# A change to a kernel

A Trainium2 kernel in raw Bass. Each change is traced through the code before it is run; then its result is given, and at the end why.

## The inputs

The reference program's inputs, by name, type and shape:

~~~text
x: float32 [128, 128, 384]
adj: float32 [128, 128, 128]
L0_gnn_Wl: float32 [2, 384, 384]
L0_gnn_bl: float32 [2, 384]
L0_gnn_Ws: float32 [2, 384, 384]
L0_gnn_bs: float32 [2, 384]
L0_gnn_Wr: float32 [2, 384, 384]
L0_gnn_br: float32 [2, 384]
L0_gnn_ln_w: float32 [2, 384]
L0_gnn_ln_b: float32 [2, 384]
L0_ffn_enc_w: float32 [384, 64]
L0_ffn_enc_b: float32 [64]
L0_ffn_sw_w: float32 [64, 8]
L0_ffn_sw_b: float32 [8]
L0_ffn_w1: float32 [8, 384, 64]
L0_ffn_b1: float32 [8, 64]
L0_ffn_w2: float32 [8, 64, 384]
L0_ffn_b2: float32 [8, 384]
~~~

## The kernel

This version passes the check below. Parts that the changes do not touch are left out, as marked.

~~~python
from contextlib import ExitStack
import numpy as np
import concourse.bass as bass
from concourse import mybir
F32 = mybir.dt.float32
F32R = mybir.dt.float32r
I32 = mybir.dt.int32
U32 = mybir.dt.uint32
ALU = mybir.AluOpType
ACT = mybir.ActivationFunctionType
AX_X = mybir.AxisListType.X
P = 128
# ... lines 13 to 18 left out
def build(nc, x, adj, Wl, bl, Ws, bs, Wr, br, ln_w, ln_b,
          enc_w, enc_b, sw_w, sw_b, w1, b1, w2, b2, out):
    B, S, D = x.shape
    L = Wl.shape[0]
    C = D // P
    E, _, R = w1.shape
    TOKENS = B * S
# ... lines 26 to 32 left out
    BATCH = 4
    RING = 8
    FRONT, ROUNDER = TILE, float(1 << 23)
    assert S == P and D == C * P and C == 3 and L == 2 and 2 * R == P and B % RING == 0 and CAP % P == 0
# ... lines 37 to 39 left out
    with ctx:
# ... lines 41 to 47 left out
        bank = [ctx.enter_context(nc.psum_tensor(f"bank{k}", [P, 512], F32)) for k in range(8)]
# ... lines 49 to 70 left out
        ends_done, tiles_ready = sem("ends_done"), sem("tiles_ready")
        gnn_ctx = ExitStack()
        with gnn_ctx:
# ... lines 74 to 108 left out
            rows = sb("rows", [P, RING, WORDS], F32, gnn_ctx)
# ... lines 110 to 125 left out
            ones = sb("ones", [P, P], F32, gnn_ctx)
            earlier = sb("earlier", [P, P], F32, gnn_ctx)
# ... lines 128 to 138 left out
            one_hot = sb("one_hot", [P, BATCH, E], F32, gnn_ctx)
            counts = ring_sb(2, "counts", [P, BATCH + 1, E])
# ... lines 141 to 146 left out
            for name, shape in (("bases", [P, E]), ("held", [P, E]), ("rough", [P, E]), ("rounded", [P, E]),
                                ("tiles_of", [P, E]), ("lower", [P, E, E]), ("lower_tiles", [P, E, E]),
                                ("tiles_upto", [P, E]), ("behind", [P, E]), ("skipped", [P, E]), ("skip", [P, 1]),
                                ("expert", [P, 1]), ("expert_at_most", [P, 1]), ("experts", [P, E + 1]),
                                ("ends", [P, E + 1]), ("own_end", [P, E + 1]), ("end", [P, 1]), ("number", [P, 1]),
                                ("straight", [P, 1]), ("twice", [P, 1]), ("twice_wide", [P, P]), ("position", [P, T]), ("in_expert", [P, 1]), ("in_buckets", [P, 1]), ("row", [P, 1])):
                per_tile[name] = sb(f"per_tile_{name}", shape, F32, gnn_ctx)
            x_loaded = [sem(f"x_loaded{k}") for k in range(2)]
            xres_loaded = sem("xres_loaded")
            adj_loaded = [sem(f"adj_loaded{k}") for k in range(ADJS)]
            x1_bn_done, x1_stats_done, x1_eps_added, x1_rstd_done, x1_scale_ready = map(sem, (
                "x1_bn_done", "x1_stats_done", "x1_eps_added", "x1_rstd_done", "x1_scale_ready"))
            x1T_done, x1T_copied, logits_done, rows_taken, logits_turned, logits_read = map(sem, (
                "x1T_done", "x1T_copied", "logits_done", "rows_taken", "logits_turned", "logits_read"))
            picks_built = sem("picks_built")
            neg_ready, lowest_done, below_ready, odds_ready, odds_sum_done, prob_ready = map(sem, (
                "neg_ready", "lowest_done", "below_ready", "odds_ready", "odds_sum_done", "prob_ready"))
            key_done, best_done, one_hot_ready = map(sem, ("key_done", "best_done", "one_hot_ready"))
            carried, first_added, second_added, third_added, counts_ready = map(sem, (
                "carried", "first_added", "second_added", "third_added", "counts_ready"))
            places_done, placed_done, dest_done, ids_done, ids_moved, dest_ready = map(sem, (
                "places_done", "placed_done", "dest_done", "ids_done", "ids_moved", "dest_ready"))
            table, table_done, table_turned = map(sem, ("table", "table_done", "table_turned"))
            bias_loaded = sem("bias_loaded")
            ln1_bn_done, ln1_stats_done = sem("ln1_bn_done"), sem("ln1_stats_done")
            ln1_eps_added, ln1_rstd_done, ln1_scale_ready = sem("ln1_eps_added"), sem("ln1_rstd_done"), sem("ln1_scale_ready")
            h0_ready = sem("h0_ready")
            hT_done, hThi_ready, hTlo_ready = map(sem, ("hT_done", "hThi_ready", "hTlo_ready"))
            own_done, max_done, negmax_ready, exp_done = map(sem, ("own_done", "max_done", "negmax_ready", "exp_done"))
            delta_ready, own_ready, deltaT_done, deltaThi_ready, deltaTlo_ready = map(sem, (
                "delta_ready", "own_ready", "deltaT_done", "deltaThi_ready", "deltaTlo_ready"))
            uphi_ready, downhi_ready, uplo_ready, downlo_ready = map(sem, (
                "uphi_ready", "downhi_ready", "uplo_ready", "downlo_ready"))
            denom_done, denomsq_done = map(sem, ("denom_done", "denomsq_done"))
            opened = sem("opened")
            selfseed_ready, leftseed_ready, rightseed_ready = map(sem, ("selfseed_ready", "leftseed_ready", "rightseed_ready"))
            left_done, right_done, ctx_done = map(sem, ("left_done", "right_done", "ctx_done"))
            seed_cleared = sem("seed_cleared")
            selfterm_ready, lefthi_ready, leftlo_ready, righthi_ready, rightlo_ready = map(sem, (
                "selfterm_ready", "lefthi_ready", "leftlo_ready", "righthi_ready", "rightlo_ready"))
            bn_done, stats_done, eps_added, scale_ready, centred, tail_done, relu_done = map(sem, (
                "bn_done", "stats_done", "eps_added", "scale_ready", "centred", "tail_done", "relu_done"))
            x1_ready = sem("x1_ready")
            hT_bank, turned_bank, score_bank = bank[0], bank[1], bank[7]
            left_bank, right_bank, own_bank = bank[2], bank[3], bank[4]
            ctx_banks = (bank[5], bank[6])
            setup_bank = bank[1]
            EXPO, TURNED = slice(P, 2 * P), slice(0, P)
            SLOT = (slice(0, P), slice(P + D, P + D + P))
            WINDOW = (slice(0, P + D), slice(P, P + D + P))
            SCORES = (slice(0, P), slice(D, P + D))
            SELF = (slice(P, P + D), slice(0, D))
            TURNED_X1, TURNED_X1_LAST = slice(2 * P, 4 * P), slice(3 * P, 4 * P)
            PART = P // BATCH
# ... lines 201 to 207 stand in the diff
            route_parts = setup_bank[:, C * P:C * P + (C + 1) * E]
            weight_banks = (bank[4], bank[5], bank[6])
            LAG = 2
            UNITS = L * B
            FIRST, LAST = LAG + 1 + 3 * RING, B - 2 - ADJS
            assert RING % ADJS == 0 and FIRST % 2 == 1
            TURN_LAG, LOGIT_LAG, CHOICE_LAG, PLACE_LAG, SCATTER_LAG = LAG + 2, LAG + 3, LAG + 4, LAG + 5, LAG + 6
            def place(s, l):
                if l == 0:
                    return s if isinstance(s, int) and s < LAG else s * 2 - LAG
                return s + B if isinstance(s, int) and s + LAG >= B else s * 2 + (LAG + 1)
            def known(s, l, key):
                return None if isinstance(s, int) and not 0 <= s < B else (s, l, key)
            def around(i, key, half):
                if half == 0:
                    return (known(i, 0, key), known(i - 1 - LAG, 1, key - 1 - LAG) or known(i - 1, 0, key - 1),
                            known(i - LAG, 1, key - LAG) or known(i + 1, 0, key + 1))
                return (known(i - LAG, 1, key - LAG), known(i, 0, key) or known(i - 1 - LAG, 1, key - 1 - LAG),
                        known(i + 1, 0, key + 1) or known(i + 1 - LAG, 1, key + 1 - LAG))
            def second(i, key, half):
                if isinstance(i, int) and i < LAG:
                    return known(i + 1 - LAG, 1, key + 1 - LAG) or known(i + 2, 0, key + 2)
                if half == 0:
                    return known(i + 1, 0, key + 1) or known(i + 1 - LAG, 1, key + 1 - LAG)
                return (known(i + 1 - LAG, 1, key + 1 - LAG) if known(i + 1, 0, key + 1)
                        else known(i + 2 - LAG, 1, key + 2 - LAG))
            def slots(i, key):
                for half in range(2):
                    u, w, v = around(i, key, half)
                    if u or (isinstance(i, int) and i == B + LAG and half == 0):
                        yield half, u, w, v, second(i, key, half) if u else None
                    else:
                        yield half, None, None, None, None
            def number(u, half):
                n = place(u[0], u[1])
                return n, n % 2 if isinstance(n, int) else half
            def later(n):
                return not isinstance(n, int) or n > 0
            def steps(eng, step):
                for i in range(0, B + SCATTER_LAG):
                    step(i, i)
            def sample(i, key, lag):
                return None if isinstance(i, int) and not 0 <= i - lag < B else (i - lag, (key - lag) % RING)
            def batch_end(i, key, lag):
                s = sample(i, key, lag)
                return s if s and s[1] % BATCH == BATCH - 1 else None
            def leaving(i, key, half):
                for back in range(2):
                    end = batch_end(i, key, SCATTER_LAG + back)
                    if end and isinstance(end[0], int) and end[0] == B - 1:
# ... lines 258 to 261 left out
            def passed(i):
                return min(UNITS, UNITS - (B + LAG - i)) if isinstance(i, int) and i >= B else 0
# ... lines 264 to 278 left out
            with nc.Block() as block:
# ... lines 280 to 339 left out
                def _(pe):
                    def turn_h(v, n):
# ... lines 342 to 349 left out
                        for c in range(C):
                            last = pe.transpose(hT_bank[:, c * P:(c + 1) * P], rows[:, c * P:(c + 1) * P], ident[:])
                        last.then_inc(hT_done, 1)
                    def project(o, l, m, k):
                        for c in range(C):
                            hi, lo = own_hi[:, l, c, SLOT[k]], own_lo[:, l, c, SLOT[k]]
                            pe.matmul(o, hi, w_hi(l, m, c), start=False, stop=False, skip_group_check=True)
                            pe.matmul(o, hi, w_lo(l, m, c), start=False, stop=False, skip_group_check=True)
                            last = pe.matmul(o, lo, w_hi(l, m, c), start=False, stop=(c == C - 1), skip_group_check=True)
                        return last
                    def own_products(u, n, k):
# ... lines 361 to 364 left out
                        for c in range(C):
                            hi, lo = own_hi[:, l, c, SLOT[k]], own_lo[:, l, c, SLOT[k]]
                            own_w_hi, own_w_lo = own_hi[:, l, c, WINDOW[k]], own_lo[:, l, c, WINDOW[k]]
                            pe.matmul(own_bank[:], hi, own_w_hi, start=False, stop=False, skip_group_check=True)
                            pe.matmul(own_bank[:], hi, own_w_lo, start=False, stop=False, skip_group_check=True)
                            last = pe.matmul(own_bank[:], lo, own_w_hi, start=False, stop=(c == C - 1), skip_group_check=True)
                        last.then_inc(own_done, 1)
                    def project_left(u, n, k):
                        pe.wait_ge(leftseed_ready, n + 1)
                        project(left_bank[:, 0:D], u[1], 0, k).then_inc(left_done, 1)
# ... lines 375 to 384 left out
                    def aggregate(n, k):
                        o = ctx_banks[k][:, 0:D]
                        pe.wait_ge(selfterm_ready, n + 1)
                        pe.wait_ge(leftlo_ready, n + 1)
                        up_hi, up_lo = deltaT_hi[:, 0:P], deltaT_lo[:, 0:P]
                        down_hi, down_lo = deltaT_hi[:, P:2 * P], deltaT_lo[:, P:2 * P]
                        pe.wait_ge(uphi_ready, n + 1)
                        pe.matmul(o, up_hi, left_hi[:], start=False, stop=False, skip_group_check=True)
                        pe.matmul(o, up_hi, left_lo[:], start=False, stop=False, skip_group_check=True)
                        pe.wait_ge(rightlo_ready, n + 1)
                        pe.wait_ge(downhi_ready, n + 1)
                        pe.matmul(o, down_hi, right_hi[:], start=False, stop=False, skip_group_check=True)
                        pe.matmul(o, down_hi, right_lo[:], start=False, stop=False, skip_group_check=True)
                        pe.wait_ge(uplo_ready, n + 1)
                        pe.matmul(o, up_lo, left_hi[:], start=False, stop=False, skip_group_check=True)
                        pe.wait_ge(downlo_ready, n + 1)
                        pe.matmul(o, down_lo, right_hi[:], start=False, stop=True, skip_group_check=True
                                  ).then_inc(ctx_done, 1)
                    def turn_x1_first(s, k, n):
                        pe.wait_ge(x1_ready, s + 1)
                        pe.wait_ge(deltaTlo_ready, n)
                        if later(s):
                            pe.wait_ge(x1T_copied, s)
                        for c in range(2):
                            pe.transpose(turned_bank[:, (2 + c) * P:(3 + c) * P], rows[:, k, c * P:(c + 1) * P], ident[:])
                    def turn_x1_last(s, k, n):
                        pe.wait_ge(hThi_ready, n)
                        if after(s, 1) and k % BATCH == 0:
                            pe.wait_ge(rows_taken, s)
                        pe.transpose(hT_bank[:, TURNED_X1_LAST], rows[:, k, 2 * P:3 * P], ident[:]).then_inc(x1T_done, 1)
                    def score_bank_free(n, u):
                        if u or n == UNITS:
                            pe.wait_ge(delta_ready, n + 1 if u else n)
                        else:
                            pe.wait_ge(exp_done, n + 1)
                    def logits(s, k, n):
                        pe.wait_ge(route_made, 1)
                        pe.wait_ge(hThi_ready, n)
                        for c in range(C):
                            for t in range(BATCH):
                                last = pe.matmul(logit_rows_of[t * PART:(t + 1) * PART, :], route_w[:, c, :],
                                                 x1T[:, t, c * P:(c + 1) * P],
                                                 start=(c == 0), stop=(c == C - 1), skip_group_check=True)
                        last.then_inc(logits_done, BATCH)
                    def turn_logits(s, k, n):
                        pe.wait_ge(rows_taken, s + 1)
                        pe.wait_ge(picks_built, 2)
                        pe.wait_ge(deltaTlo_ready, n)
                        if after(s, 1):
                            pe.wait_ge(logits_read, s + 1 - BATCH)
                        pe.matmul(logits_of, logit_rows[:], row_picks[:].rearrange("p t e -> p (t e)"),
# ... lines 436 to 443 stand in the diff
                        pe.matmul(places_of, earlier[:], one_hot[:].rearrange("p t e -> p (t e)"), start=True, stop=False)
                        pe.matmul(places_of, ones[:], side[:, 0:BATCH, :].rearrange("p t e -> p (t e)"),
                                  start=False, stop=True).then_inc(places_done, BATCH)
                    def make_router():
                        pe.wait_ge(const_in, 16 * CONST_LOADS)
                        for c in range(C):
                            last = pe.transpose(setup_bank[0:R, c * P:(c + 1) * P], enc_in[:, c, :], ident[:])
                        last.then_inc(encT_done, 1)
                        pe.wait_ge(encT_made, 1)
                        pe.wait_ge(encb_made, 1)
                        for c in range(C):
                            pe.matmul(route_parts[:, c * E:(c + 1) * E], encT[:, c, :], sw_in[:], start=True, stop=True)
                        pe.matmul(route_parts[:, C * E:(C + 1) * E], encb_wide[:], sw_in[:],
                                  start=True, stop=True).then_inc(route_done, 1)
                    def turn_weights(l):
                        pe.wait_ge(wt_in[l], 16 * 3)
                        for m in range(3):
                            for dc in range(C):
                                n = (l * 3 + m) * C + dc
                                if n >= 3:
                                    pe.wait_ge(wT_lo_made, n - 2)
                                for oc in range(C):
                                    last = pe.transpose(weight_banks[n % 3][:, oc * P:(oc + 1) * P],
                                                        stage[:, m, l, oc, dc * P:(dc + 1) * P], ident[:])
                                last.then_inc(wT_done, 1)
                    def open_banks():
                        pe.wait_ge(wT_lo_made, 3 * C * L)
                        pe.wait_ge(wT_hi_made, 3 * C * L)
                        pe.wait_ge(ident_r_made, 1)
                        for b in (left_bank, right_bank, own_bank, *ctx_banks):
                            pe.matmul(b[:, 0:D], ident_r[:], wT_hi[:, 0, 0, 0, :], start=True, stop=True)
                        pe.matmul(own_bank[:, D:D + P], ident_r[:], wT_hi[:, 0, 0, 0, 0:P], start=False, stop=True,
                                  skip_group_check=True).then_inc(opened, 1)
                    def step(i, key):
                        for half, u, _, v, t in slots(i, key):
                            n = passed(i)
                            if u:
                                n, odd = number(u, half)
                                project_left(u, n, odd)
                                project_right(u, n, odd)
                            turning = half == 1 and sample(i, key, TURN_LAG)
                            routed = half == 0 and sample(i, key, LOGIT_LAG)
                            counted = half == 1 and batch_end(i, key, PLACE_LAG)
                            scored = half == 1 and batch_end(i, key, LOGIT_LAG)
                            if routed:
# ... lines 489 to 498 stand in the diff
                                turn_delta(n)
                            if turning:
                                turn_x1_last(*turning, n + 2 if t else UNITS)
                            if t:
                                turn_h(t, n + 2)
                            if v:
                                own_products(v, n + 1, 1 - odd)
                            if u:
                                aggregate(n, odd)
                            if u and isinstance(i, int) and i == 0:
                                make_router()
                    assert C == 3
                    pe.wait_ge(ident_made, 1)
                    turn_h((0, 0, 0), 0)
                    for l in range(L):
                        turn_weights(l)
                    open_banks()
# ... lines 516 to 525 stand in the diff
                                 ).then_inc(table_turned, 1)
                    pe.wait_ge(table_done, 3)
                    pe.matmul(twice_of, per_tile["twice_wide"][0:TILES, :], ident[0:TILES, 0:TILES], start=True, stop=True
                              ).then_inc(table_turned, 1)
                @block.scalar
                def _(act):
                    def exponentials(n, odd):
                        act.wait_ge(negmax_ready, n + 1)
                        if later(n):
                            act.wait_ge(delta_ready, n)
                        act.activation(score_bank[:, EXPO], own_bank[:, SCORES[odd]], ACT.Exp, bias=neg_max[odd][:, 0:1],
                                       scale=float(D) ** -0.5, accum_out=exp_sum[odd][:, 0:1]).then_inc(exp_done, 1)
                    def seed_left(u, n):
                        if later(n):
                            act.wait_ge(leftlo_ready, n)
                            act.wait_ge(lefthi_ready, n)
                        act.copy(left_bank[:, 0:D], bias_rep[0][:, u[1], :]).then_inc(leftseed_ready, 1)
                    def seed_right(u, n):
                        if later(n):
                            act.wait_ge(rightlo_ready, n)
                            act.wait_ge(righthi_ready, n)
                        act.copy(right_bank[:, 0:D], bias_rep[1][:, u[1], :]).then_inc(rightseed_ready, 1)
                    def seed_own(u, n, k):
                        if later(n):
                            act.wait_ge(exp_done, n)
                            act.wait_ge(selfterm_ready, n)
                        else:
                            act.wait_ge(seed_cleared, 2)
                        act.copy(own_bank[:], own_seed[:, u[1], WINDOW[k]]).then_inc(selfseed_ready, 1)
                    def self_term(n, odd):
                        act.wait_ge(own_done, n + 1)
                        act.wait_ge(own_ready, n + 1)
                        if not isinstance(n, int) or n > 1:
                            act.wait_ge(tail_done, n - 1)
                        act.activation(ctx_banks[odd][:, 0:D], own_bank[:, SELF[odd]], ACT.Copy,
                                       scale=sum_own[odd][:, 0:1]).then_inc(selfterm_ready, 1)
                    def normalise_x(s, k):
                        act.wait_ge(ln1_scale_ready, s + 1)
                        if later(s):
                            act.wait_ge(hT_done, place(s - 1, 0) + 1)
                        act.activation(h0[:], x_in[k][:], ACT.Identity, bias=ln1_shift[:, 0:1],
                                       scale=ln1_scale[:, 0:1]).then_inc(h0_ready, 1)
                    def high_left(n):
                        act.wait_ge(left_done, n + 1)
                        if later(n):
                            act.wait_ge(ctx_done, n)
                        act.copy(left_hi[:], left_bank[:, 0:D]).then_inc(lefthi_ready, 1)
                    def high_right(n):
                        act.wait_ge(right_done, n + 1)
# ... lines 575 to 683 left out
                def _(dve):
# ... lines 685 to 701 left out
                    def masked_sums(u, n, odd):
# ... lines 703 to 710 left out
                        dve.tensor_tensor_reduce(delta[:], score_bank[:, EXPO], adj_in[key % ADJS][:], 1.0, 0.0,
# ... lines 712 to 748 left out
                    def low_left(n):
                        dve.wait_ge(lefthi_ready, n + 1)
                        dve.tensor_tensor(left_lo[:], left_bank[:, 0:D], left_hi[:].bitcast(F32), ALU.subtract
# ... lines 752 to 775 left out
                    def x1_stats(s, k):
# ... lines 777 to 781 left out
                        if later(s):
                            dve.wait_ge(x1_scale_ready, s)
                        dve.nop(nofuse=True)
                        dve.bn_aggr(x1_mv[:], x1_bn[:]).then_inc(x1_stats_done, 1)
                    def read_logits(s, k):
# ... lines 787 to 791 left out
                        dve.tensor_tensor(neg_logits[:], logits_of.rearrange("p (t e) -> p t e", e=E),
                                          rows[:, first:first + BATCH, SCALE].unsqueeze(2).broadcast_to([P, BATCH, E]),
                                          ALU.mult).then_inc(logits_read, BATCH)
                        dve.wait_ge(logits_read, s + 1)
                        dve.tensor_tensor(neg_logits[:], neg_logits[:],
                                          route_nb[:].unsqueeze(1).broadcast_to([P, BATCH, E]), ALU.add
                                          ).then_inc(neg_ready, BATCH)
                    def compare_logits(s):
# ... lines 800 to 805 left out
                        dve.tensor_tensor(below[:], neg_logits[:], lowest[:].unsqueeze(2).broadcast_to([P, BATCH, E]),
                                          ALU.subtract).then_inc(below_ready, BATCH)
                    def weigh(s, k):
# ... lines 809 to 812 left out
                        if after(s, 1):
                            dve.wait_ge(one_hot_ready, s + 1 - BATCH)
                        dve.scalar_tensor_tensor(key_of[:], below[:], 0.0,
                                                 rank[:].unsqueeze(1).broadcast_to([P, BATCH, E]),
# ... lines 817 to 819 left out
                    def choose(s):
# ... lines 821 to 823 left out
                        if after(s, 1):
                            dve.wait_ge(dest_done, s + 1 - BATCH)
                            dve.wait_ge(counts_ready, s + 1 - BATCH)
                        dve.tensor_tensor(one_hot[:], key_of[:], best[:].unsqueeze(2).broadcast_to([P, BATCH, E]),
                                          ALU.is_equal).then_inc(one_hot_ready, BATCH)
                    def read_places(s):
                        dve.wait_ge(places_done, s + 1)
                        if after(s, 1):
                            dve.wait_ge(dest_done, s + 1 - BATCH)
                        dve.tensor_tensor(placed[:], places_of.rearrange("p (t e) -> p t e", e=E), one_hot[:], ALU.mult
                                          ).then_inc(placed_done, BATCH)
# ... lines 835 to 842 left out
                    def destinations(s, k):
                        first = k - (BATCH - 1)
                        dve.wait_ge(ids_done, s + 1)
                        dve.wait_ge(placed_done, s + 1)
# ... lines 847 to 861 left out
                    def tile_table():
                        o = {name: t[0:TILES] for name, t in per_tile.items()}
                        dve.wait_ge(ends_done, 1)
                        dve.wait_ge(route_consts_made, 1)
                        dve.tensor_tensor(o["held"], ends_of[0:TILES, :], o["bases"], ALU.subtract).then_inc(table, 1)
                        dve.tensor_copy(o["ends"][:, 0:E], ends_of[0:TILES, :]).then_inc(table, 1)
# ... lines 868 to 875 left out
                        dve.tensor_tensor(o["lower_tiles"], o["lower"],
                                          o["tiles_of"].unsqueeze(1).broadcast_to([TILES, E, E]), ALU.mult
# ... lines 878 to 881 left out
                        dve.tensor_scalar(o["behind"], o["tiles_upto"], o["number"][:, 0:1], None, ALU.is_le
                                          ).then_inc(table, 1)
                        dve.wait_ge(table, 8)
                        dve.tensor_reduce(o["expert"], o["behind"], AX_X, ALU.add).then_inc(table, 1)
                        dve.tensor_tensor_reduce(o["skipped"], o["behind"], o["tiles_of"], 1.0, 0.0, ALU.mult, ALU.add,
# ... lines 887 to 913 left out
                        dve.tensor_scalar(o["twice_wide"], ones[0:TILES, :], o["twice"][:, 0:1], None, ALU.mult
# ... lines 915 to 919 left out
                    def constants():
# ... lines 921 to 928 left out
                        dve.memset(ones[:], 1.0).then_inc(filled, 1)
                        for e in range(E):
                            dve.memset(counts[1][:, BATCH, e:e + 1], float((e * CAP + FRONT) // P)).then_inc(filled, 1)
# ... lines 932 to 951 left out
                    def step(i, key):
                        for half, u, w, v, _ in slots(i, key):
# ... lines 954 to 957 left out
                            chosen = half == 1 and batch_end(i, key, CHOICE_LAG)
# ... lines 959 to 1000 left out
                            if chosen:
                                choose(chosen[0])
# ... lines 1003 to 1014 left out
                    def first_steps(i, key):
                        step(i, key)
                        if isinstance(i, int) and i == 0:
                            dve.wait_ge(filled, 1)
                            dve.wait_ge(const_in, 16 * CONST_LOADS)
                            dve.tensor_scalar(encb_wide[:], ones[0:R, :], encb_col[:, 0:1], None, ALU.mult
                                              ).then_inc(encb_made, 1)
                            centre_encoder()
                            router()
                    steps(dve, first_steps)
                    tile_table()
                @block.gpsimd
                def _(pool):
                    def split_hT(n, odd, l):
                        pool.wait_ge(hThi_ready, n + 1)
                        if not isinstance(n, int) or n > 1:
                            pool.wait_ge(right_done, n - 1)
                        pool.tensor_tensor(own_lo[:, l, :, SLOT[odd]], hT[:].rearrange("p (c t) -> p c t", c=C),
                                           own_hi[:, l, :, SLOT[odd]].bitcast(F32), ALU.subtract).then_inc(hTlo_ready, 1)
                    def x1_scale(s, k):
                        pool.wait_ge(x1_stats_done, s + 1)
                        if later(s):
                            pool.wait_ge(x1_rstd_done, s)
                        pool.nop(nofuse=True)
                        pool.tensor_scalar(x1_t[:], x1_mv[:, 1:2], LN_INPUT_EPS, None, ALU.add).then_inc(x1_eps_added, 1)
                        pool.wait_ge(x1_eps_added, s + 1)
                        pool.tensor_tensor(rows[:, k, SCALE:SCALE + 1], x1_t[:], minus_half[:, 0:1], ALU.pow
                                           ).then_inc(x1_rstd_done, 1)
                        pool.wait_ge(x1_rstd_done, s + 1)
                        pool.nop(nofuse=True)
                        pool.tensor_scalar(rows[:, k, SHIFT:SHIFT + 1], x1_mv[:, 0:1], rows[:, k, SCALE:SCALE + 1], -1.0,
                                           ALU.mult, ALU.mult).then_inc(x1_scale_ready, 1)
                    def count(s, k):
                        now = counts[k // BATCH]
                        carry = counts[1 - k // BATCH][:, BATCH, :]
                        pool.wait_ge(one_hot_ready, s + 1)
                        if after(s, 1):
                            pool.wait_ge(counts_ready, s + 1 - BATCH)
                        else:
                            pool.wait_ge(filled, 1 + E)
                        if after(s, 2):
                            pool.wait_ge(places_done, s + 1 - 2 * BATCH)
                        pool.tensor_copy(now[:, 0, :], carry).then_inc(carried, BATCH)
                        pool.tensor_tensor(now[:, 1:5, :], one_hot[:], carry.unsqueeze(1).broadcast_to([P, BATCH, E]),
                                           ALU.add).then_inc(first_added, BATCH)
                        pool.wait_ge(first_added, s + 1)
                        pool.tensor_tensor(now[:, 2:5, :], now[:, 2:5, :], one_hot[:, 0:3, :], ALU.add
                                           ).then_inc(second_added, BATCH)
                        pool.wait_ge(second_added, s + 1)
                        pool.tensor_tensor(now[:, 3:5, :], now[:, 3:5, :], one_hot[:, 0:2, :], ALU.add
                                           ).then_inc(third_added, BATCH)
                        pool.wait_ge(third_added, s + 1)
                        pool.tensor_tensor(now[:, 4:5, :], now[:, 4:5, :], one_hot[:, 0:1, :], ALU.add
                                           ).then_inc(counts_ready, BATCH)
                    def scatter(s, slot):
                        pool.wait_ge(dest_ready, s + 1)
                        pool.nop(nofuse=True)
                        pool.indirect_dma_start(
                            buckets, bass.IndirectOffsetOnAxis(ap=dest_words[:, slot:slot + 1].bitcast(U32), axis=0),
                            rows[:, slot, :], None
                        ).then_inc(scattered[slot], 16)
                    def cut_high(n):
                        pool.wait_ge(deltaThi_ready, n + 1)
                        if later(n):
                            pool.wait_ge(ctx_done, n)
                        pool.nop(nofuse=True)
                        pool.affine_select(out=deltaT_hi[:, 0:P], in_=turned_hi[:], compare_op=ALU.is_gt, fill=0.0,
                                           base=0, pattern=[[-1, P]], channel_multiplier=1).then_inc(uphi_ready, 1)
                        pool.affine_select(out=deltaT_hi[:, P:2 * P], in_=turned_hi[:], compare_op=ALU.is_gt, fill=0.0,
                                           base=0, pattern=[[1, P]], channel_multiplier=-1).then_inc(downhi_ready, 1)
                    def cut_low(n):
                        pool.wait_ge(deltaTlo_ready, n + 1)
                        pool.nop(nofuse=True)
                        pool.affine_select(out=deltaT_lo[:, 0:P], in_=turned_lo[:], compare_op=ALU.is_gt, fill=0.0,
                                           base=0, pattern=[[-1, P]], channel_multiplier=1).then_inc(uplo_ready, 1)
                        pool.affine_select(out=deltaT_lo[:, P:2 * P], in_=turned_lo[:], compare_op=ALU.is_gt, fill=0.0,
                                           base=0, pattern=[[1, P]], channel_multiplier=-1).then_inc(downlo_ready, 1)
                    def square_denominator(n, odd):
                        pool.wait_ge(denom_done, n + 1)
                        if not isinstance(n, int) or n > 1:
                            pool.wait_ge(eps_added, n - 1)
                        pool.nop(nofuse=True)
                        pool.tensor_scalar(denom_sq[odd][:], denom[odd][:], denom[odd][:, 0:1], LN_LAYER_EPS,
                                           ALU.mult, ALU.mult).then_inc(denomsq_done, 1)
                    def layer_scale(n, odd):
                        pool.wait_ge(stats_done, n + 1)
                        pool.wait_ge(denomsq_done, n + 1)
                        pool.tensor_tensor(var_e[odd][:], mv[odd][:, 1:2], denom_sq[odd][:], ALU.add
                                           ).then_inc(eps_added, 1)
                        pool.wait_ge(eps_added, n + 1)
                        if not isinstance(n, int) or n > 1:
                            pool.wait_ge(tail_done, n - 1)
                        pool.tensor_tensor(out_scale[odd][:], var_e[odd][:], minus_half[:, 0:1], ALU.pow
                                           ).then_inc(scale_ready, 1)
                    def x_scale(s):
                        pool.wait_ge(ln1_stats_done, s + 1)
                        if later(s):
                            pool.wait_ge(h0_ready, s)
                        pool.nop(nofuse=True)
                        pool.tensor_scalar(ln1_t[:], ln1_mv[:, 1:2], LN_INPUT_EPS, None, ALU.add
                                           ).then_inc(ln1_eps_added, 1)
                        pool.wait_ge(ln1_eps_added, s + 1)
                        pool.tensor_tensor(ln1_scale[:], ln1_t[:], minus_half[:, 0:1], ALU.pow
                                           ).then_inc(ln1_rstd_done, 1)
                        pool.wait_ge(ln1_rstd_done, s + 1)
                        pool.nop(nofuse=True)
                        pool.tensor_scalar(ln1_shift[:], ln1_mv[:, 0:1], ln1_scale[:, 0:1], -1.0,
                                           ALU.mult, ALU.mult).then_inc(ln1_scale_ready, 1)
                    def step(i, key):
                        for half, u, w, _, t in slots(i, key):
                            if half == 0 and isinstance(i, int) and i < LAG:
                                x_scale(i + 2)
                            if w:
                                layer_scale(*number(w, 1 - half))
                            if u:
                                n, odd = number(u, half)
# ... lines 1131 to 1137 stand in the diff
                            if u:
                                cut_high(n)
                                cut_low(n)
                            if half == 0 and known(i + 2, 0, key + 2) and not (isinstance(i, int) and i < LAG):
                                x_scale(i + 2)
                            if measured:
                                x1_scale(*measured)
                            if t:
                                split_hT(n + 2, odd, t[1])
                    pool.memset(minus_half[:], -0.5)
                    pool.memset(ident[:], 0.0).then_inc(zeroed, 1)
                    pool.wait_ge(zeroed, 1)
                    pool.nop(nofuse=True)
                    pool.affine_select(out=ident[:], in_=ident[:], compare_op=ALU.not_equal, fill=1.0,
                                       base=0, pattern=[[-1, P]], channel_multiplier=1).then_inc(ident_made, 1)
                    x_scale(0)
                    split_hT(0, 0, 0)
                    x_scale(1)
                    split_hT(1, 1, 0)
                    for e in range(E):
                        pool.memset(rank[:, e:e + 1], float(E - e))
                    pool.memset(row_picks[:], 0.0).then_inc(picks_built, 1)
                    pool.wait_ge(picks_built, 1)
                    pool.nop(nofuse=True)
                    pool.affine_select(out=row_picks[:], in_=row_picks[:], compare_op=ALU.not_equal, fill=1.0,
                                       base=0, pattern=[[-PART, BATCH], [-1, E]], channel_multiplier=1
                                       ).then_inc(picks_built, 1)
                    pool.wait_ge(filled, 1)
                    pool.affine_select(out=earlier[:], in_=ones[:], compare_op=ALU.is_gt, fill=0.0,
                                       base=0, pattern=[[1, P]], channel_multiplier=-1)
                    pool.iota(ids[:], pattern=[[P, BATCH]], base=0, channel_multiplier=1,
                              allow_small_or_imprecise_dtypes=True).then_inc(ids_made, 1)
                    pool.wait_ge(pads_cleared, 1)
                    pool.iota(pads[:].bitcast(I32)[:, :, ID], pattern=[[1, T]], base=TOKENS, channel_multiplier=T
                              ).then_inc(pads_made, 1)
                    for name, pattern, base, by_partition in (
                            ("bases", [[CAP, E]], FRONT, 0), ("experts", [[1, E + 1]], 0, 0), ("number", [[1, 1]], 0, 1),
                            ("straight", [[1, 1]], FRONT, TILE), ("lower", [[1, E], [-1, E]], 0, 0), ("position", [[1, T]], 0, T)):
                        pool.iota(per_tile[name][:], pattern=pattern, base=base, channel_multiplier=by_partition,
                                  allow_small_or_imprecise_dtypes=True).then_inc(row_consts, 1)
                    pool.wait_ge(row_consts, 6)
                    pool.nop(nofuse=True)
                    pool.tensor_scalar(per_tile["lower"][:], per_tile["lower"][:], 0.0, None, ALU.is_ge
                                       ).then_inc(route_consts_made, 1)
                    steps(pool, step)
        ffn_ctx = ExitStack()
        with ffn_ctx:
            def ring_sb(n, name, shape, dt=F32):
# ... lines 1186 to 1222 left out
            with nc.Block() as block:
                @block.sync
                def _(sp):
# ... lines 1226 to 1233 left out
                    for k in range(RING):
                        sp.wait_ge(scattered[k], 16 * (B // RING))
# ... lines 1236 to 1242 left out
                def _(pe):
                    def turn(j, k):
# ... lines 1245 to 1250 left out
                        for c in range(C):
                            o = first[:, c * TILE:(c + 1) * TILE] if c < 2 else last_bank[:, 0:TILE]
                            for t in range(T):
                                last = pe.transpose(o[:, t * P:(t + 1) * P],
                                                    n2_rows[k % 2][:, t, c * P:(c + 1) * P], ident[:])
                        last.then_inc(turned, 1)
                    def hidden(j, k):
# ... lines 1258 to 1263 left out
                        for c in range(C):
                            last = pe.matmul(o, w1_pick[k % 2][:, c, :, :].rearrange("p h r -> p (h r)"),
                                             n2T[k % 2][:, c, :], start=(c == 0), stop=(c == C - 1))
                        last.then_inc(hidden_done, 1)
# ... lines 1268 to 1290 left out
                def _(act):
# ... lines 1292 to 1298 left out
                    def pick_w1(j, k):
# ... lines 1300 to 1302 left out
                        act.copy(w1_pick[k % 2][:], w1_all[:, e, :, :].unsqueeze(2).broadcast_to([P, C, 2, R])
# ... lines 1304 to 1431 left out
~~~

## The check

Each version is built for the chip and then run in the instruction-level simulator with its race detector on. The run must end, and the outputs must be finite and agree with the reference within bounds. A version can fail by a data race, a semaphore race, a deadlock, NaN or inf, wrong values, a read of memory that it has not written, or a refusal by the build. The simulator fills memory that was never written with NaN and refuses most reads of bytes that still belong to an earlier tile. The race detector takes semaphore waits and drains, with what follows from them, as order. Queue order serves between TensorE's matmuls and transposes, except in the row-tile case below; on another engine it does not order a compute instruction's write after an earlier compute instruction's read, whatever the distance. It also counts as data races, when nothing orders them, two engines on one PSUM bank and 32-partition quadrant, reads included; two matmuls from different row tiles of one tiling mode into one bank and quadrant; and two Pool instructions in which different Q7 cores both read or both write the same 16 partitions, the cores being counted from each operand's start partition. A wait on an engine's compute instruction covers its earlier compute instructions. Most reads of SBUF or PSUM bytes last written under another tensor's name are refused, padding included.

## Change 1, to the kernel above

~~~diff
--- before.py
+++ after.py
@@ -201,7 +201,7 @@
             logit_rows_of = hT_bank[:, TURNED_X1_LAST]
             logits_of = turned_bank[:, P:P + BATCH * E]
             places_of = score_bank[:, 2 * P + BATCH * E:2 * P + 2 * BATCH * E]
-            ends_of = score_bank[:, 2 * P + 2 * BATCH * E:2 * P + 2 * BATCH * E + E]
+            ends_of = left_bank[:, 0:E]
             rows_of = score_bank[0:1, 2 * P + 3 * BATCH * E:2 * P + 3 * BATCH * E + TILES]
             experts_of = score_bank[0:1, 2 * P + 3 * BATCH * E + TILES:2 * P + 3 * BATCH * E + 2 * TILES]
             twice_of = hT_bank[:, 0:TILES]
@@ -436,8 +436,27 @@
                                   start=True, stop=True).then_inc(logits_turned, BATCH)
                     def places(s, k, n, u):
                         score_bank_free(n, u)
+                        pe.wait_ge(one_hot_ready, s + 1)
+                        if s == B - 1:
+                            pe.wait_ge(counts_ready, s + 1 - BATCH)
+                            pe.wait_ge(placed_done, s + 1 - BATCH)
+                            carry = counts[1 - k // BATCH][:, BATCH, :]
+                            pe.matmul(places_of, earlier[:], one_hot[:].rearrange("p t e -> p (t e)"),
+                                      start=True, stop=False, skip_group_check=True)
+                            pe.matmul(places_of.rearrange("p (t e) -> p t e", e=E), ones[:],
+                                      carry.unsqueeze(1).broadcast_to([P, BATCH, E]),
+                                      start=False, stop=False, skip_group_check=True)
+                            for behind in range(1, BATCH):
+                                last = pe.matmul(places_of[:, behind * E:BATCH * E], ones[:],
+                                                 one_hot[:, 0:BATCH - behind, :].rearrange("p t e -> p (t e)"),
+                                                 start=False, stop=(behind == BATCH - 1), skip_group_check=True)
+                            last.then_inc(places_done, BATCH)
+                            pe.matmul(ends_of, ones[:], carry, start=True, stop=False)
+                            for t in range(BATCH):
+                                last = pe.matmul(ends_of, ones[:], one_hot[:, t, :], start=False, stop=(t == BATCH - 1))
+                            last.then_inc(ends_done, 1)
+                            return
                         pe.wait_ge(counts_ready, s + 1)
-                        pe.wait_ge(one_hot_ready, s + 1)
                         if after(s, 1):
                             pe.wait_ge(placed_done, s + 1 - BATCH)
                         side = counts[k // BATCH]
@@ -489,10 +508,10 @@
                                 pe.wait_ge(x1T_copied, routed[0] + 1)
                                 if routed[1] % BATCH == BATCH - 1:
                                     logits(*routed, n + 2 if t else UNITS)
+                            if turning:
+                                turn_x1_first(*turning, n)
                             if counted:
                                 places(*counted, n, u)
-                            if turning:
-                                turn_x1_first(*turning, n)
                             if scored:
                                 turn_logits(*scored, n)
                             if u:
@@ -516,10 +535,6 @@
                     turn_h((1, 0, 1), 1)
                     own_products((0, 0, 0), 0, 0)
                     steps(pe, step)
-                    pe.wait_ge(counts_ready, B)
-                    pe.wait_ge(placed_done, B)
-                    pe.matmul(ends_of, ones[:], counts[(B // BATCH - 1) % 2][:, BATCH, :], start=True, stop=True
-                              ).then_inc(ends_done, 1)
                     pe.wait_ge(table_done, 2)
                     pe.transpose(rows_of, per_tile["row"][0:TILES, :], ident[0:TILES, 0:TILES])
                     pe.transpose(experts_of, per_tile["expert_at_most"][0:TILES, :], ident[0:TILES, 0:TILES]
@@ -1131,7 +1146,7 @@
                                 square_denominator(n, odd)
                             measured = half == 1 and sample(i, key, TURN_LAG)
                             chosen = half == 0 and batch_end(i, key, PLACE_LAG)
-                            if chosen:
+                            if chosen and chosen[0] != B - 1:
                                 count(*chosen)
                             for s, k, slot in leaving(i, key, half):
                                 scatter(s, slot)
~~~

### Trace

1. Hunks in order.
 - `ends_of` moves from `score_bank` (bank[7]) to `left_bank[:, 0:E]` (bank[2]).
 - `places` gains a branch for `s == B - 1`: `one_hot_ready`, `counts_ready` and `placed_done` waits, five matmuls into `places_of`, five into `ends_of`, increments of `places_done` and `ends_done`, then `return`. The `one_hot_ready` wait moves ahead of `counts_ready`.
 - PE `step`: `turn_x1_first` now precedes `places`.
 - PE tail: the `counts_ready` B wait, the `placed_done` B wait and the `ends_of` matmul go.
 - Pool `step`: `count` is skipped for sample B-1.

2. When the branch runs. `PLACE_LAG` is LAG+5 = 7 and `counted` needs half 1, so s = B-1 comes at i = B+6. `steps` runs i to B+SCATTER_LAG-1 = B+7, so it is reached once. B is a multiple of 8, so k = 7, k // BATCH = 1 and `carry` is `counts[0][:, 4, :]`. That slot was written by `count` for the batch ending at B-5 (k = 3). B is at least 8, so that batch exists.

3. Are the values equal? Old `count`: now[1:5] = one_hot[0:4] + carry, then now[2:5] += one_hot[0:3], now[3:5] += one_hot[0:2], now[4] += one_hot[0]. Hence now[t] = carry + sum of one_hot[j], j < t. New `places_of`: `earlier` times one_hot, `ones` times carry in all four blocks, then for behind = 1, 2, 3 the columns behind*E to 4E gain one_hot[0:4-behind]. Block 0 gets carry; block 1 gets one_hot[0]; block 2 gets one_hot[1] and [0]; block 3 gets [2], [1], [0]. This matches. `ends_of` gets carry plus all four one-hots, which is the old now[4]. The seed (e*CAP+FRONT)/P is the per-partition carry, as before.

4. Written bits. The first `places_of` matmul has `start=True` over all BATCH*E columns and all partitions, so the bits of those columns become set; the later `start=False` matmuls add, including those on column subsets. The PSUM page of the Trainium skill gives this rule: bits clear over the bank, then add where set. For `ends_of` the first matmul again starts the group. It clears bank[2]'s bits, and `project` relies on set bits there. Does a projection follow? The last layer-1 unit is sample B-1 at i = B+1, half 1, five steps earlier, so none does.

5. Operands. `carry.unsqueeze(1).broadcast_to([P, BATCH, E])` is a moving operand with a zero step in a free dimension; its partitions come from dim 0. The output view is [P, 4, E], contiguous. All are F32 and start on partition 0. The `places_of` group's `stop=True` covers only the last E columns, but each of those matmuls carries `skip_group_check=True`, and `stop` has no effect on the hardware. The `ends_of` group starts and stops on the same region.

6. Is `left_bank` free of readers at i = B+6? Its readers are `high_left` on ACT (`lefthi_ready`) and `low_left` on DVE, which waits `lefthi_ready` n+1 and signals `leftlo_ready`. PE's `aggregate` for the final unit waits `leftlo_ready` UNITS, which carries the ACT read with it. The ACT `seed_left` precedes both through `leftseed_ready` and the projection. Both engines are finished with bank[2] before PE writes it.

7. Reads of new inputs. `one_hot` for B-1 is ready through `one_hot_ready` B; `carry` through `counts_ready` B-4, which Pool raises on its last addition. No later `choose` or `count` overwrites either, as B-1 is the last sample. `earlier` and `ones` were already ordered by the first `places`, which waits `counts_ready` behind Pool's constants. Rewriting `places_of` is held by `placed_done` B-4, and `score_bank_free` at n = UNITS waits `delta_ready` UNITS.

8. Who needed the removed count? Printed waits on `counts_ready` are in `choose` (at most B-4), `count` itself and `places` (B-4 for the last). The final value is now B-4, and every printed wait is met. Whether an omitted line waits for B is not visible.

9. Removed `placed_done` B. PE could then write `rows_of` in bank[7] while DVE still reads `places_of` of B-1. PE first waits `table_done` 2. DVE issues `tile_table` after all `steps`, including `read_places(B-1)`; the increments of `table_done` stand in omitted lines, evidently of that table. A wait on them covers DVE's earlier read. Meanwhile the `ends_of` matmuls touch bank[2] while DVE may read bank[7], so no collision arises there. `ends_done` is attached to the last `ends_of` matmul, and DVE waits for it before reading `ends_of`.

10. Does the swap close a cycle? `turn_x1_first` at step i handles sample i-4 and waits `x1_ready` for it. That sample's layer-1 unit ran at i-2, half 1, with its follow-up around i-1, half 0 (`around` gives w = i-3 at half 0). `places` at step i serves the batch ending i-7, so its consumer `read_places` has no printed reason to come before step i-1's work. `x1T_copied` s concerns the preceding sample only. PE holding `places` behind these waits therefore closes no cycle visible in print.

11. Did `places` shield bank[1]? `turn_x1_first` writes `turned_bank`, where DVE `read_logits` reads `logits_of`. Formerly at i = s+7 the `one_hot_ready` wait in `places` came first and implied that read. But `turn_logits` for the batch is at i = s+5, and `turn_x1_first` also runs at s+6, where no `places` runs. That already needed the read finished; its `deltaTlo_ready` wait names a DVE instruction after the preceding half's work. At the tail, i = B+2 is the swapped step for batch B-5, and the same write at B+1 has no such shield, so the read is already behind. For B-1 there is no later turn: turning ends at B+3, while its `turn_logits` is at B+4.

12. Weighing. The sums agree block by block and no printed wait is starved. The riskiest new access is the `ends_of` write into bank[2], closed by `pe.wait_ge(leftlo_ready, n + 1)` in the last `aggregate`; next is the dropped `placed_done` wait, closed by `table_done`. The remaining doubt is an omitted waiter on `counts_ready` and the builder's view of the partial stop. The forecast is a pass.

Verdict before the run: it passes the check (chance of passing: 77 in 100).

### Result

The version failed with a data race.

~~~text
RaceCondition: Single-core race (core 0)
READ(rows) without proper synchronization with prior op WRITE(rows) which is Pool instruction #3121, but this READ is only synchronized with Pool instructions through #3120. The current op is SDMA packets on SWDGE queue 0 (qPoolDynamic) engines 0,1,2,3,4,5,6,7,8,9,10,11,12,13,14,15 (#127 on engine 0).
Prior Instruction I-46570 :  PL TensorScalarPtr out=[dt.float32@rows_set+3101:[[3104, 128], [1, 1]]] in=[dt.float32@x1_mv_set:[[2, 128], [1, 1]], dt.float32@rows_set+3100:[[3104, 128], [1, 1]], -1] op0=AluOpType.mult reverse0=False op1=AluOpType.mult reverse1=False apply_transpose=False is_tensor_scalar_addr=False is_scalar_tensor_tensor=False is_tensor_tensor_scan=False negate_second_output=False  update:S[x1_scale_ready]++1
Current Instruction I-46600 :  PL DMACopy out=[dt.float32@buckets_set:[[388, 133376], [1, 388]]] in=[dt.float32@rows_set+2716:[[3104, 128], [1, 388]], dt.uint32@dest_words_set+7:[[8, 128], [1, 1]], R[Pool_last_index_46598]] queue=qPoolDynamic mode=Copy oob_is_err=True cce_op=AluOpType.bypass single_packet=False ant_dge_precooked=False  update:S[scattered7]+=16
~~~

## Trying a fix

The message names the scatter of slot 7. Its DMA reads `rows` words 2716 to 3103, starting at 7 * 388, and Pool #3121 writes word 3101, the `SHIFT` word. The DMA is ordered only behind #3120. In `x1_scale`, the wait on `x1_rstd_done` covers the `pow` that writes word 3100, but nothing waits for the following `SHIFT` write of the last sample. Other samples have the wait on `x1_scale_ready` in the next sample's `x1_stats`. Sample B-1 has no successor. Formerly `count(B-1)` ran on Pool after that write, and `counts_ready` B carried it through PE and DVE to `dest_ready`. The condition `chosen[0] != B - 1`, with the new branch of `places`, removed that path. A repair must order the last scatter behind the last `SHIFT` write, for example by a wait on `x1_scale_ready` B. A wait in `scatter` stands at the reader and keeps the shortened path to `places` free of it.

~~~diff
--- before.py
+++ after.py
@@ -1083,4 +1083,6 @@
                                            ).then_inc(counts_ready, BATCH)
                     def scatter(s, slot):
+                        if s == B - 1:
+                            pool.wait_ge(x1_scale_ready, B)
                         pool.wait_ge(dest_ready, s + 1)
                         pool.nop(nofuse=True)
~~~

The wait counts the increment of the reported write itself, so the slot 7 DMA is ordered behind it. All B increments come from Pool's earlier `x1_scale` calls, the last at step B+3, so the wait can neither starve nor race with a later increment. The remaining risk is a second order that only `count(B-1)` supplied, in the last scatter or in `tile_table`, or a fault in the `ends_of` group in bank[2]. Both seem less likely than a pass. Chance of passing: 85 in 100.

The patched version passed the check.

The run confirms that ordering the last scatter behind `x1_scale_ready` B clears the race and that no second fault shows; the patched version was not run on a chip. The patch cures the fault. It gives up only the freedom of the last batch's four scatters to start before the `SHIFT` write, and keeps the skipped count and the `ends_of` group. The try's path through DVE to `dest_ready` is likely, since that increment stands in left-out lines.

## Why change 1 failed

The rule is the check's own: a wait on an engine's compute instruction covers its earlier compute instructions, and apart from such waits and drains nothing orders the scatter's DMA behind a write that Pool issued before it. Before the change, Pool's own waits inside `count(B-1)`, such as `pool.wait_ge(first_added, s + 1)`, protected the last `SHIFT` write, because the additions that they count stood later in Pool's program and the scatter is issued after those waits. `pe.wait_ge(counts_ready, s + 1)` in `places` covered the write too, on the path that the try names. The change removed both for sample B-1.

The Trainium skill's GPSIMD page says a Pool instruction's completion does not hold back the next one. The SHIFT write was issued well before the choice, PE and DVE work leading to the scatter, but to the detector that distance is no order; whether a chip would show stale data was not run.

The trace in hindsight. Step 8 went wrong. It asked "Who needed the removed count?" and listed only waits on the value of `counts_ready`. It assumed the semaphore guarded nothing but `counts`. A wait on the removed Pool instructions had also covered every earlier Pool compute write.

No step visited `scatter`, whose slice `rows[:, slot, :]` includes SHIFT, so step 12 ranked the wrong accesses.

Step 11 closes partly by arguing that an earlier step already needed the read finished, which leans on the passing code. The block sums of step 3, the counts in step 2 and the bank[2] argument in step 6 survive a recount, and the patched version passed with all of them in place.

To carry over. When a change drops a signalled instruction or a wait on one, list the signalling engine's earlier reads and writes, and check every later access that was ordered behind them only through that wait. Include waits of the engine on its own instructions, and DMAs issued on the same queue.
